# A change to a kernel

A Trainium2 kernel in raw Bass. Each change is traced through the code before it is run; then its result is given, and at the end why.

## The inputs

From the reference program:

~~~python
kernel_name = 'mk_macaron_d2_jaxref_r8_45e3f5'
~~~

The reference program's inputs, by name, type and shape:

~~~text
L0_attn_x: float32 [1, 1024, 256]
L0_attn_Wq: float32 [256, 256]
L0_attn_bq: float32 [256]
L0_attn_Wk: float32 [256, 256]
L0_attn_bk: float32 [256]
L0_attn_Wv: float32 [256, 256]
L0_attn_bv: float32 [256]
L0_attn_Wo: float32 [256, 256]
L0_attn_bo: float32 [256]
L0_ffn_gate_w: float32 [2, 256]
L0_ffn_w_gate: float32 [2, 1024, 256]
L0_ffn_w_up: float32 [2, 1024, 256]
L0_ffn_w_down: float32 [2, 256, 1024]
L1_attn_in_proj_w: float32 [1344, 256]
L1_attn_conv_w: float32 [768, 1, 4]
L1_attn_conv_b: float32 [768]
L1_attn_dt_bias: float32 [64]
L1_attn_A_log: float32 [64]
L1_attn_D: float32 [64]
L1_attn_norm_w: float32 [512]
L1_attn_out_proj_w: float32 [256, 512]
L1_ffn_rw1: float32 [256, 128]
L1_ffn_rw2: float32 [128, 8]
L1_ffn_w1: float32 [8, 256, 1024]
L1_ffn_b1: float32 [8, 1024]
L1_ffn_w2: float32 [8, 1024, 256]
L1_ffn_b2: float32 [8, 256]
~~~

## The kernel

This version passes the check below. Parts that the changes do not touch are left out, as marked.

~~~python
from contextlib import ExitStack
import concourse.bass as bass
from concourse import mybir
F32 = mybir.dt.float32
F16 = mybir.dt.float16
BF16 = mybir.dt.bfloat16
I32 = mybir.dt.int32
U32 = mybir.dt.uint32
ALU = mybir.AluOpType
ACT = mybir.ActivationFunctionType
AX = mybir.AxisListType
P = 128
T = 1024
D = 256
NT = T // P
KD = D // P
FF = 1024
CF = FF // P
E0, E1 = 2, 8
# ... lines 20 to 22 left out
SLAB = KD * FF + CF
BANK = 512
SLABS = 4
H0, DK = 16, 16
INTER, STATE, NH, HD = 512, 128, 64, 8
CONV_K = 4
# ... lines 29 to 31 left out
class Count:
    def __init__(self, sem, base):
        self.sem, self.base = sem, base
    def __call__(self, value):
        return self.sem, value + self.base
class Chain:
    def __init__(self, eng, sem):
        self.eng, self.sem, self.n = eng, sem, 0
# ... lines 40 to 43 left out
class Region:
    def __init__(self, tensor, size):
        self.tensor, self.size, self.at = tensor, size, 0
    def take(self, shape, dt, parts=P):
        n = 1
        for s in shape:
            n *= s
        width = {F32: 4, I32: 4, U32: 4, F16: 2, BF16: 2}[dt]
        size = (n * width + 31) // 32 * 32
        assert self.at + size <= self.size, ("region is full", self.at + size, self.size)
        ap = self.tensor[0:parts, self.at // 4:(self.at + size) // 4]
        if dt != F32:
            ap = ap.bitcast(dt)
        self.at += size
        ap = ap[:, 0:n]
        if len(shape) > 1:
            names = "abcd"[:len(shape)]
            ap = ap.rearrange(f"p ({' '.join(names)}) -> p {' '.join(names)}", **dict(zip(names, shape)))
        return ap
# ... lines 63 to 75 left out
    for _ in range(n):
        eng.matmul(c.bank(bank), c.ones16[:, :], wide, start=True, stop=True)
def layernorm_stage(c, src, XN, stored=None):
# ... lines 79 to 89 left out
    order, ready, combine = src["order"], src["ready"], src["combine"]
    tok = lambda t: slice(t * P, (t + 1) * P)
    def dve(eng):
        for i in range(NT + 3):
# ... lines 94 to 99 left out
            if i < NT:
# ... lines 101 to 103 left out
                eng.wait_ge(*ready(i))
# ... lines 105 to 147 left out
    return dict(dve=dve, act=act, pe=pe, pool=pool, xn=s_xn, hi=s_hi, lo=s_lo)
def split_weights(c, jobs, stage, hi_engine=None, lo_engine=None, after=None):
    chunks = []
    for src, hi, lo in jobs:
# ... lines 152 to 159 left out
    def sync(eng):
        for i, (src, hi, lo, a, w) in enumerate(chunks):
            if i < 2 and after is not None:
                eng.wait_ge(*after)
            if i >= 2:
                eng.wait_ge(*s_lo(i - 1))
            eng.dma_start(stage[0:src.shape[0], i % 2, 0:w], src[:, a:a + w]).then_inc(s_in[i % 2].sem, 16)
    def hi_part(eng):
        for i, (src, hi, lo, a, w) in enumerate(chunks):
# ... lines 169 to 177 left out
    def lo_step(eng, i):
        src, hi, lo, a, w = chunks[i]
# ... lines 180 to 185 left out
    def fetch(eng, i):
        src, hi, lo, a, w = chunks[i]
        eng.dma_start(stage[0:src.shape[0], i % 2, 0:w], src[:, a:a + w]).then_inc(s_in[i % 2].sem, 16)
    def begin(eng):
        if after is not None:
            eng.wait_ge(*after)
        fetch(eng, 0)
        fetch(eng, 1)
    def chunk(eng, i):
        eng.wait_ge(*s_in[i % 2](16 * (i // 2 + 1)))
        src, hi, lo, a, w = chunks[i]
        eng.tensor_copy(hi[:, a:a + w], stage[0:src.shape[0], i % 2, 0:w]).then_inc(s_hi.sem, 1)
# ... lines 198 to 202 left out
        return dict(begin=begin, chunk=chunk, done=s_lo, count=len(chunks))
    progs = {"sync": sync, hi_engine: hi_part}
    if hi_engine != lo_engine:
        progs[lo_engine] = lo_part
    return dict(progs, done=s_lo, count=len(chunks))
def first_weights(c, A, raw, router, router_raw, mats):
# ... lines 209 to 212 left out
    def sync(eng):
        for i, (src, hi, lo) in enumerate(mats):
            for j in range(4):
                at = slice(j * size // 4, (j + 1) * size // 4)
                eng.dma_start(raw[:, i, at], src[:, at]).then_inc(s_in[i].sem, 16)
# ... lines 218 to 222 left out
        for i, (src, hi, lo) in enumerate(mats):
# ... lines 224 to 226 left out
        for i, (src, hi, lo) in enumerate(mats):
            eng.wait_ge(*s_hi(i + 2))
            eng.tensor_tensor(lo, raw[:, i, :], hi, ALU.subtract).then_inc(s_lo.sem, 1)
    return dict(sync=sync, router_dve=router_dve, act=act, dve=dve, done=s_lo, count=1 + len(mats))
def moe_stage(c, src, E, TOPK, NB, gated, W, region, meanwhile=None, weights_act=None, weights_dve=None, weights_sync=None):
# ... lines 232 to 255 left out
    before = region.take([E], F32)
# ... lines 257 to 266 left out
    at = region.at
    h = region.take([2, FF], F32)
    end = region.at
    region.at = at
# ... lines 271 to 273 left out
    region.at = end
# ... lines 275 to 307 left out
    s_h1 = n("h1", NB if gated else 2 * NB)
# ... lines 309 to 320 left out
    s_xd = c.sem("x_rows", NT)
# ... lines 322 to 329 left out
    def pe(eng):
        L["pe"](eng)
        for ready in W["router_ready"]:
            eng.wait_ge(*ready)
# ... lines 334 to 397 left out
        def first(b, p):
# ... lines 399 to 408 left out
            ins.then_inc(s_h1.sem, 1)
        def first_turned(b, p, q, first_use=False):
# ... lines 411 to 414 left out
            for j in range(CF):
# ... lines 416 to 421 left out
                if j % half == half - 1:
                    ins.then_inc(s_h1.sem, 1)
# ... lines 424 to 447 left out
        for ready in W["block_ready"]:
            eng.wait_ge(*ready)
# ... lines 450 to 495 left out
    def act(eng):
        L["act"](eng)
        if not gated:
            W["bias_act"](eng)
            for s in range(HALVES):
                eng.wait_ge(*s_hid(s + 1))
                eng.activation(hid[:, s * BANK:(s + 1) * BANK], c.bank(s), ACT.Gelu).then_inc(s_hida.sem, 1)
        eng.wait_ge(*s_d(1))
        eng.activation(ex[:, :, :], lg[:, :, :], ACT.Exp).then_inc(s_ex.sem, 1)
# ... lines 505 to 509 left out
        def block_act(b, p):
            eng.wait_ge(*s_h1(b + 1))
            eng.activation(h[:, p, :], c.banks(0, 2), ACT.Silu).then_inc(s_a.sem, 1)
        def block_gelu(b, p, s, first_use=False):
            if not first_use:
                eng.wait_ge(*s_hl(2 * b - 2))
            for q in range(2):
                eng.wait_ge(*s_h1(2 * b + q + 1))
                for j in range(q * CF // 2, (q + 1) * CF // 2):
                    ins = eng.activation(h[:, p, j * P:(j + 1) * P], c.banks(2 * p, 2)[:, j * P:(j + 1) * P], ACT.Gelu,
                                         bias=slabs[s][:, KD * FF + j:KD * FF + j + 1])
# ... lines 521 to 545 left out
        else:
# ... lines 547 to 555 left out
            for s in range(HALVES):
                eng.activation(coefT[:, s * BANK:(s + 1) * BANK], c.bank(2 + s)[0:2 * E, :], ACT.Copy).then_inc(s_cfc.sem, 1)
# ... lines 558 to 568 left out
        ins = eng.tensor_tensor(mk[:, 0, :, :], cand[:, :, :], over_e(sm[:, :, 1]), ALU.is_equal)
# ... lines 570 to 711 left out
    def combine_first(eng, t):
# ... lines 713 to 715 left out
        ins = eng.scalar_tensor_tensor(c.X[:, t, :], yg[t][:, 0, :], wkh[:, 0, t:t + 1], c.X[:, t, :], ALU.mult, ALU.add)
        ins.then_inc(s_xd.sem if TOPK == 1 else s_add.sem, 1)
    def combine_second(eng, t):
        eng.wait_ge(*s_add(t + 1))
        eng.scalar_tensor_tensor(c.X[:, t, :], yg[t][:, 1, :], wkh[:, 1, t:t + 1], c.X[:, t, :], ALU.mult, ALU.add)\
            .then_inc(s_xd.sem, 1)
    def pool(eng):
        L["pool"](eng)
        if not gated:
            W["bias_pool"](eng)
        def slab_in(b):
            if b >= SLABS:
                eng.wait_ge(*s_h(2 * (b - SLABS) + 2))
            eng.indirect_dma_start(slabs[b % SLABS], None, W["slab_rows"], bass.IndirectOffsetOnAxis(ap=widx[:, b:b + 1], axis=0))\
                .then_inc(s_w1[b % SLABS].sem, 16)
        if not gated:
            eng.wait_ge(*s_wi(1))
            for ready in W["slab_ready"]:
                eng.wait_ge(*ready)
# ... lines 735 to 753 left out
        for b in (2, 3):
            if not gated:
# ... lines 756 to 758 left out
        for b in range(NB):
            if b + 4 < NB:
                if not gated:
                    slab_in(b + SLABS)
# ... lines 763 to 766 left out
    def sync(eng):
        if weights_sync is not None:
            weights_sync(eng)
        for p in range(2):
            eng.wait_ge(*s_ys[p](16 * ((NB + 1 - p) // 2)))
        rows = c.y_dram[1:1 + T * TOPK, :].rearrange("(k t p) d -> t p k d", k=TOPK, t=NT)
# ... lines 773 to 779 stand in the diff
    s_g = n("g", 1)
    s_gz = n("gz", 2)
    s_c = n("c", 1)
# ... lines 783 to 787 left out
    gb = region.take([E1, CF], F32)
    gz = region.take([E1, CF, 2], F16)
    cbT = region.take([2, E1], F32)
    b2s = region.take([D], F32, parts=E1)
    def store_w1(eng):
        eng.wait_ge(*w1_split["done"](w1_split["count"]))
        rows = A["w1_rows"].rearrange("(e p) c -> p e c", p=P)
        for i, w in enumerate((w1_h, w1_l)):
            w = w.bitcast(F32).rearrange("p (e c) -> p e c", e=E1)
            for a in (0, E1 // 2):
                part = slice(a, a + E1 // 2)
                eng.dma_start(rows[:, part, i * KD * FF // 2:(i + 1) * KD * FF // 2], w[:, part, :]).then_inc(s_rows.sem, 16)
        eng.dma_start(A["w1_rows"][:, KD * FF:KD * FF + CF], A["b1slab"]).then_inc(s_rows.sem, 16)
    def sync(eng):
        for w in after:
            eng.wait_ge(*w)
        eng.dma_start(rw2, A["rw2"]).then_inc(s_in.sem, 16)
        eng.dma_start(gb[:, :, :], A["b1col"].rearrange("p (e c) -> p e c", e=E1)).then_inc(s_in.sem, 16)
        eng.dma_start(b2s, A["b2"]).then_inc(s_in.sem, 16)
        eng.dma_start(cb[E1:2 * E1, :], A["b2"]).then_inc(s_in.sem, 16)
        for w in w2_stored:
            eng.wait_ge(*w)
        half = w2_h.shape[1] // 2
        for a in (0, half):
            for dst, src in ((w2_h, "w2h_dram"), (w2_l, "w2l_dram")):
                eng.dma_start(dst[:, a:a + half], A[src][:, a:a + half]).then_inc(s_w2.sem, 16)
# ... lines 814 to 821 left out
    def bias_pe(eng):
        eng.wait_ge(*s_gz(2))
        eng.wait_ge(*s_w2(64))
        for a in range(KD):
            for e in range(E1):
                i = 0
                for j in range(CF):
                    at = e * CF * D + j * D + a * P
                    for w in (w2_h, w2_l):
                        col = 2 * (a * E1 + e)
                        ins = eng.matmul(c.bank(6)[:, col:col + 2], w[:, at:at + P], gz[:, e, j, :], start=(i == 0), stop=(i == 2 * CF - 1))
                        i += 1
        ins.then_inc(s_c.sem, 1)
# ... lines 835 to 839 left out
    def bias_dve(eng):
        eng.wait_ge(*s_c(1))
        sums = c.bank(6)[:, 0:2 * KD * E1].rearrange("p (a e l) -> p a e l", a=KD, l=2)
        eng.tensor_reduce(cbT[:, :, :], sums, AX.X, ALU.add).then_inc(s_ct.sem, 1)
    def bias_add(eng):
        eng.wait_ge(*s_cr(1))
        eng.tensor_tensor(cb[0:E1, :], c.bank(7)[0:E1, 0:D], b2s, ALU.add).then_inc(s_cb.sem, 1)
# ... lines 847 to 854 left out
CHUNKS = 20
# ... lines 856 to 872 left out
    out, at = [], 0
    p, i = divmod(g + M_LEAD, NS)
    if 0 <= p < PAIRS:
        at = sum(M_STEPS[:i])
# ... lines 877 to 884 left out
def attention_stage(c, src, A, region, mats, mats_ready, stage, stage_free, before_heads):
# ... lines 886 to 889 left out
    at = region.at
    XN = region.take([NT, D], F32)
    region.at = at
# ... lines 893 to 897 left out
    spent.at = region.size
    qs, ks = ([x[:, i, :] for i in range(STACKS - 1)] + [spent.take([T], F16)] for x in (qs, ks))
    at = region.at
    qk = {m: tuple(region.take([KD, T], F16) for _ in range(2)) for m in ("wq", "wk")}
    end = region.at
    region.at = at
    pt = region.take([RING, 4, BANK], F32)
    region.at = max(end, region.at)
    at = region.at
# ... lines 907 to 910 left out
    region.at = at
    maskf = region.take([4, P], F32)
    bv = region.take([D], F32)
    region.at = end
    bias = region.take([2, KD], F32)
# ... lines 916 to 925 left out
    s_c = n("c", 16 * 4)
# ... lines 927 to 951 left out
    s_wl = c.sem("split_lo", CHUNKS)
# ... lines 953 to 955 left out
    s_xd = c.sem("x_rows", NT)
    PROJ = [(m, e, s) for e in range(KD) for m in ("wk", "wq") for s in range(T // BANK)]
    ORDER = {"wq": (0, 0, 1), "wk": (0, 1, 0)}
    def stacks(eng, p, part=None):
# ... lines 960 to 966 left out
    def sync(eng):
        eng.wait_ge(*src["done"](src["count"]))
        eng.dma_start(bias[:, :, :], A["bqk"].rearrange("p (a b) -> p a b", a=2)).then_inc(s_c.sem, 16)
        eng.dma_start(bv[:, :], A["bv"]).then_inc(s_c.sem, 16)
        eng.dma_start(bo[:, :], A["bo"]).then_inc(s_c.sem, 16)
        eng.dma_start(maskf[:, :, :], A["causal"].rearrange("p (a b) -> p a b", a=4)).then_inc(s_c.sem, 16)
        def max_rows(p, s):
            eng.wait_ge(*s_mt(2 * p + s + 1))
            rows = A["max_dram"][p, s].rearrange("a r -> (a r)")
            eng.dma_start(rows.rearrange("(c b r) -> b c r", b=4, r=32), mt[:, s, :]).then_inc(s_ms[s].sem, 16)
            eng.wait_ge(*s_ms[s](16 * (p + 1)))
            rows = rows.rearrange("(a j y q) -> a j y q", j=2, y=2, q=2 * P)
            for j in range(2):
                row = qs[p % STACKS][64 * j + MAX_ROW:64 * j + MAX_ROW + 1, :].rearrange("o (y g q) -> o y g q", y=2, g=2)
                eng.dma_start(row[:, :, s], rows[0:1, j]).then_inc(s_mr[p % 2].sem, 16)
        for e in range(KD):
            for j, m in enumerate(("wk", "wq")):
                eng.wait_ge(*s_pl(4 * e + 2 * j + 2))
                for g, part_ in enumerate(ORDER[m]):
                    eng.dma_start(A[m + "_dram"][g, e * P:(e + 1) * P, :], qk[m][part_][:, e, :]).then_inc(s_pd[e].sem, 16)
            if e == 0:
                eng.wait_ge(*s_pd[0](16 * 6))
                eng.wait_ge(*s_m(1))
                stacks(eng, 0)
        eng.wait_ge(*s_pd[1](16 * 6))
        for p in range(PAIRS):
            for s in range(2):
                max_rows(p, s)
# ... lines 995 to 1139 left out
    def act(eng):
        L["act"](eng)
        eng.wait_ge(*s_c(64))
# ... lines 1143 to 1165 left out
    def dve(eng):
        L["dve"](eng)
        link = c.dve_link
        eng.wait_ge(*s_c(64))
# ... lines 1170 to 1256 left out
        for t in range(HALF):
# ... lines 1258 to 1263 left out
            for s in range(2):
                u = GROUPS[s][t]
                eng.tensor_tensor(c.X[:, u, :], c.bank(2 * (t // 2) + s)[:, t % 2 * D:(t % 2 + 1) * D], c.X[:, u, :], ALU.add).then_inc(s_xd.sem, 1)
    def pool(eng):
        L["pool"](eng)
        before_heads(eng)
        eng.wait_ge(*s_c(64))
# ... lines 1271 to 1277 left out
        def w2_in(h, p):
            eng.dma_start(stage[:, p, 0:W2_CHUNK], A["w2"][:, bass.ds(h * W2_CHUNK, W2_CHUNK)]).then_inc(s_wi[p].sem, 16)
        def split_w2(h, p, first_use=False):
# ... lines 1281 to 1283 left out
            eng.tensor_tensor(w2h[:, p, :], stage[:, p, 0:W2_CHUNK], zero32[:, :].to_broadcast([P, W2_CHUNK]), ALU.add).then_inc(s_wh.sem, 1)
            eng.wait_ge(*s_wh(h + 1))
            eng.tensor_tensor(w2l[:, p, :], stage[:, p, 0:W2_CHUNK], w2h[:, p, :], ALU.subtract).then_inc(s_wl.sem, 1)
            eng.wait_ge(*s_wl(h + 1))
# ... lines 1288 to 1304 left out
    return dict(pe=pe, act=act, dve=dve, pool=pool, sync=sync, done=s_xd, count=NT,
                order=[GROUPS[s][t] for t in range(HALF) for s in range(2)], ready=lambda i: s_xd(i + 1), combine=[], idle_bank=5,
# ... lines 1307 to 1324 left out
def attention_scratch():
    return dict(w2h_dram=(P, CHUNKS * W2_CHUNK, F16), w2l_dram=(P, CHUNKS * W2_CHUNK, F16), wq_dram=(3, H0 * DK, T, F16), wk_dram=(3, H0 * DK, T, F16), max_dram=(PAIRS, 2, P, 32, F16))
NX = (INTER + 2 * STATE) // P
XC = NX * P
DT_MAX = 100.0
LEVELS = 7
PAIRS_T = NT // 2
# ... lines 1332 to 1338 stand in the diff
    out = first[:lead]
# ... lines 1340 to 1346 stand in the diff
    wl = take([LEVELS + 1, NT, NH], F32)
    ub = take([LEVELS, NT, NH], F32)
    wd = take2([NT, NH], F32)
    etot = take2([NT, NH], F32)
# ... lines 1351 to 1373 stand in the diff
    gd = re.rearrange("p a t h -> p (a t h)").rearrange("p (t s) -> p t s", s=P)
    region2.at = at
    RING = 4
    xw = take2([RING, 2, INTER], F32)
    gm = take2([RING, 2, P], F32)
    x7 = take2([2, INTER], F32)
    S = take2([2, INTER], F32)
    Se = take2([INTER], F32)
    y0 = take2([INTER], F32)
    y = take2([2, INTER], F32)
    sg = take2([2, INTER], F32)
# ... lines 1385 to 1390 stand in the diff
    L = layernorm_stage(c, src, XN)
    UNITS = level_units(3)
    at_unit = {u: i for i, u in enumerate(UNITS)}
# ... lines 1394 to 1397 left out
    s_c = n("c", 16 * 6)
    s_w = n("w", 16 * 6)
    s_dp = n("dp", 1)
    s_dn = n("dn", 1)
    s_de = n("de", 1)
    s_dl = n("dl", 1)
    s_al = n("al", 1)
    s_a = n("aa", 1)
    s_xc = n("xc", NX)
    s_t0 = n("t0", NX)
    s_cv = n("cv", NX)
    s_si = n("si", NX)
    s_tb = n("tb", len(TABLES))
    s_te = n("te", len(TABLES))
    s_wl = n("wl", LEVELS + 1)
    s_tp = n("tp", 2 * 5)
    s_tc = n("tc", 2 * 5)
# ... lines 1415 to 1441 left out
    s_xd = c.sem("x_rows", NT)
    BX_AT = {-1: (0,), 0: (1,), 1: (2,), 5: (3,), 7: (4,), 12: (5,), 14: (6,)}
    def after_unit(i):
        out = []
        for p in range(PAIRS_T):
            for j in range(2):
# ... lines 1448 to 1457 stand in the diff
            for dst, name in zip(parts, ("w2h_dram", "w2l_dram")):
                eng.dma_start(dst.rearrange("p k n -> p (k n)"), A[name][:, off:off + size]).then_inc(s_w.sem, 16)
# ... lines 1460 to 1465 stand in the diff
        xT = (c.XTh, c.XTl)
        eng.wait_ge(*s_w(16 * 6))
        eng.wait_ge(*L["lo"](NT))
        for t in range(NT):
            i = 0
            for k in range(KD):
                for x, w in three(xT, (wt_h, wt_l)):
                    ins = eng.matmul(c.bank(6)[:, t * NH:(t + 1) * NH], x[:, k, t * P:(t + 1) * P], w[:, k, :],
# ... lines 1474 to 1509 stand in the diff
            ins = eng.matmul(c.bank(t // 4)[:, (t % 4) * P:(t % 4 + 1) * P], bb[:, tok], cc[:, tok], start=True, stop=True)
        ins.then_inc(s_gp.sem, 1)
        for i in range(4):
            eng.wait_ge(*s_si(i + 3))
            turned(i + 1, v[:, i, :])
        def bx(t):
# ... lines 1516 to 1518 left out
            else:
                eng.wait_ge(*s_tc(2))
# ... lines 1521 to 1545 left out
        def turn(t):
# ... lines 1547 to 1549 left out
            for g in range(INTER // P):
                ins = eng.transpose(c.bank(6)[:, g * P:(g + 1) * P], y[:, t % 2, g * P:(g + 1) * P], c.ident[:, :])
            ins.then_inc(s_yt.sem, 1)
        def output(t):
            eng.wait_ge(*s_ye(t + 1))
            eng.wait_ge(*s_wo(1))
            if t:
                eng.wait_ge(*s_xd(t))
            for g in range(INTER // P):
                ins = eng.matmul(c.bank(7)[:, 0:D], yT[:, g, :], wo[:, g, :], start=(g == 0), stop=(g == INTER // P - 1))
            ins.then_inc(s_o.sem, 1)
        todo = dict(gate=gate, turn=turn, out=output)
# ... lines 1562 to 1567 stand in the diff
            unit(i)
            for t in BX_AT.get(i, ()):
                bx(t)
            for what, t in after_unit(i):
                todo[what](t)
        for i in range(NU, NU + 4):
            for what, t in after_unit(i):
                todo[what](t)
# ... lines 1576 to 1582 stand in the diff
    def act(eng):
# ... lines 1584 to 1593 stand in the diff
            ch = CHANNELS[i]
            eng.wait_ge(*s_xc(i + 1))
            eng.activation(dest(i), c.banks(2 * (i % 3), 2), ACT.Identity, bias=conv[:, ch, CONV_K:CONV_K + 1],
                           scale=conv[:, ch, CONV_K - 1:CONV_K]).then_inc(s_t0.sem, 1)
        def decay(j):
            m, k = TABLES[j]
            dst = {"end": wl[:, k, :, :], "all": etot[:, :, :]}[m] if m != "base" else ub[:, k, :, :]
            eng.wait_ge(*s_tb(j + 1))
            eng.activation(dst, c.bank(6 + j % 2).rearrange("p (t h) -> p t h", h=NH), ACT.Exp).then_inc(s_te.sem, 1)
        def silu(i):
            eng.wait_ge(*s_cv(i + 1))
            eng.activation(dest(i), dest(i), ACT.Silu).then_inc(s_si.sem, 1)
        def turned(i):
            for q in range(2):
                eng.wait_ge(*s_tp(2 * i + q + 1))
# ... lines 1609 to 1637 stand in the diff
                eng.wait_ge(*s_y(t - 1))
            eng.activation(sg[:, t % 2, :], c.bank(5), ACT.Silu).then_inc(s_sg.sem, 1)
        def turn(t):
            eng.wait_ge(*s_y(t + 1))
            if t:
                eng.wait_ge(*s_sq(t))
            eng.activation(sq[:, :], y[:, t % 2, :], ACT.Square, scale=INTER ** -0.5, accum_out=ss[:, 0, t:t + 1]).then_inc(s_sq.sem, 1)
# ... lines 1645 to 1648 left out
        todo = dict(gate=gate, turn=turn, out=lambda t: None)
# ... lines 1650 to 1652 left out
    def dve(eng):
        L["dve"](eng)
        link = c.dve_link
        over_t = lambda i: vec[:, i, :].unsqueeze(1).to_broadcast([P, NT, NH])
        def dest(i):
            return (bb, cc)[i] if i < 2 else v[:, i - 2, :]
        def convolve(i):
            ch = CHANNELS[i]
            eng.wait_ge(*s_t0(i + 1))
            ps = c.banks(2 * (i % 3), 2)
            for k in range(CONV_K - 2, -1, -1):
                back = CONV_K - 1 - k
                ins = eng.scalar_tensor_tensor(dest(i)[:, back:T], ps[:, 0:T - back], conv[:, ch, k:k + 1],
                                               dest(i)[:, back:T], ALU.mult, ALU.add)
                if k:
                    link(ins)
            ins.then_inc(s_cv.sem, 1)
        eng.wait_ge(*s_c(16 * 6))
# ... lines 1671 to 1682 stand in the diff
        eng.wait_ge(*s_gd(1))
        eng.tensor_reduce(gl[:, :], gd[:, :, :], AX.X, ALU.add).then_inc(s_gl.sem, 1)
        def state_x(t):
            if t == 0:
                eng.wait_ge(*s_wl(1))
                eng.wait_ge(*s_tc(10))
# ... lines 1689 to 1691 left out
            eng.tensor_tensor(heads(x7[:, t % 2, :]), heads(xt[:, t, :]), spread(wl[:, LEVELS, t, :]), ALU.mult).then_inc(s_x7.sem, 1)
# ... lines 1693 to 1698 left out
        def decayed(i):
            p, k = UNITS[i]
            t = 2 * p
            eng.wait_ge(*s_wl(LEVELS + 1 - k))
            if i >= RING:
                eng.wait_ge(*s_pu(i - RING + 1))
            eng.tensor_tensor(heads(xw[:, i % RING, 0, :]), heads(xt[:, t, :]), spread(wl[:, k, t, :]), ALU.mult).then_inc(s_xa.sem, 1)
        def base(i):
            p, k = UNITS[i]
            if k == LEVELS - 1:
# ... lines 1709 to 1716 stand in the diff
        def finish(t):
            eng.wait_ge(*s_pu(at_unit[(t // 2, 0)] + 1))
            eng.wait_ge(*s_y0(t + 1))
# ... lines 1720 to 1726 left out
        def output(t):
            eng.wait_ge(*s_o(t + 1))
            eng.wait_ge(*s_rs(t + 1))
            eng.scalar_tensor_tensor(c.X[:, t, :], c.bank(7)[:, 0:D], ss[:, 1, t:t + 1], c.X[:, t, :], ALU.mult, ALU.add)\
                .then_inc(s_xd.sem, 1)
# ... lines 1732 to 1736 left out
        for i in range(NU + 4):
# ... lines 1738 to 1740 left out
            if i < NU:
                base(i)
# ... lines 1743 to 1757 left out
                output(t)
    def pool(eng):
        L["pool"](eng)
# ... lines 1761 to 1770 stand in the diff
        eng.tensor_tensor(wd[:, :, :], dt[:, :, :], gl[:, :].unsqueeze(2).to_broadcast([P, NT, NH]), ALU.mult).then_inc(s_wd.sem, 1)
        eng.wait_ge(*s_wd(1))
        eng.tensor_tensor(wd[:, :, :], wd[:, :, :], vec[:, 2, :].unsqueeze(1).to_broadcast([P, NT, NH]), ALU.add).then_inc(s_wd.sem, 1)
        def decayed(i):
            p, k = UNITS[i]
            t, slot = 2 * p, i % RING
            if i >= RING:
                eng.wait_ge(*s_pu(i - RING + 1))
# ... lines 1779 to 1784 stand in the diff
            if t:
                eng.wait_ge(*s_s(t + 1))
            eng.tensor_tensor(heads(Se[:, :]), heads(S[:, t % 2, :]), spread(etot[:, t, :]), ALU.mult).then_inc(s_se.sem, 1)
# ... lines 1788 to 1796 left out
        todo = dict(gate=diagonal, turn=rstd, out=lambda t: None)
        state(0)
        decayed(0)
        decayed(1)
# ... lines 1801 to 1811 stand in the diff
    w = v["L1_attn_in_proj_w"]
    cols = lambda m: m.T.reshape(KD, P, -1).transpose(1, 0, 2).reshape(P, -1)
    j = np.arange(P)
# ... lines 1815 to 1817 left out
    def table(m, k):
        if m == "all":
            return f(np.ones((P, P), bool))
        if m == "end":
            return f((s > l) & (s <= (l | (2 ** k - 1)))) if k else f((s == l + 1) & (l % 2 == 0))
        if k == 0:
            return f((s == l) | ((s == l - 1) & (l % 2 == 1)))
        start = (l >> (k + 1)) << (k + 1)
        return f(((l >> k) % 2 == 1) & (s >= start) & (s < start + 2 ** k))
    level = lambda k: f(((l >> k) % 2 == 1) & ((s >> k) % 2 == 0) & (s >> (k + 1) == l >> (k + 1)))
    return dict(
        mix_w=np.concatenate([cols(w[INTER:INTER + XC]), cols(w[:INTER]), cols(w[INTER + XC:])], 1),
        mix_o=v["L1_attn_out_proj_w"].T.reshape(INTER // P, P, D).transpose(1, 0, 2).reshape(P, -1),
        mix_conv=np.concatenate([v["L1_attn_conv_w"].reshape(NX, P, CONV_K), v["L1_attn_conv_b"].reshape(NX, P, 1)], 2)
        .transpose(1, 0, 2).reshape(P, -1),
        mix_vec=np.concatenate([row(v["L1_attn_dt_bias"]), row(v["L1_attn_A_log"]), row(v["L1_attn_D"])], 1),
        mix_norm=v["L1_attn_norm_w"].reshape(INTER // P, P).T,
        mix_tables=np.concatenate([table(m, k) for m, k in TABLES], 1),
        mix_levels=np.concatenate([level(k) for k in range(LEVELS)], 1),
    )
W1_FIRST = 13
def program(nc, A, out, stages="fafmsm"):
    with ExitStack() as stack:
        c = Ctx(nc, stack)
        psum = stack.enter_context(nc.psum_tensor("psum", [P, 8 * BANK], F32))
        c.bank = lambda i: psum[:, i * BANK:(i + 1) * BANK]
        c.banks = lambda i, n: psum[:, i * BANK:(i + n) * BANK]
# ... lines 1845 to 1850 left out
        widths = (NT * E0, NT * E1, 32, NT, E1 * E1, P, TOP2 * NT, 1, 1)
        iota = c.sb("iota", [P, sum(widths)], F32)
        cols = [iota[:, sum(widths[:i]):sum(widths[:i + 1])] for i in range(len(widths))]
        c.iota_e = {E: ap.rearrange("p (t e) -> p t e", e=E) for E, ap in zip((E0, E1), cols)}
        c.iota_b, c.step128, c.iota_p, c.row_ids, c.row_expert, c.row_spare = cols[2], cols[3], cols[5], cols[6], cols[7], cols[8]
        c.tri128 = cols[4].rearrange("p (a b) -> p a b", b=E1)
# ... lines 1857 to 1861 left out
        stage = c.sb("stage", [P, 2, 1024], F32)
        small = c.sb("small", [P, 512], F32)
        smallr = Region(small, 2048)
        size0 = 4 * 3 * E0 * KD * FF + 2048 + 672
        mem0 = c.sb("mem0", [P, size0 // 4], F32)
        mem1 = c.sb("mem1", [P, E1 * KD * FF], F32)
        mem2 = c.sb("mem2", [P, E1 * CF * D], F32)
        zero = mem1[:, 3 * E0 * KD * FF:3 * E0 * KD * FF + D]
# ... lines 1870 to 1884 left out
        w2_h, w2_l = (r2.take([E1 * CF * D], F16) for _ in range(2))
        rr_h, rr_l = (smallr.take([KD, P], F16) for _ in range(2))
        rw2 = smallr.take([E1], F32)
        router_raw = smallr.take([KD * E0], F32)
        flat = lambda ap: ap.rearrange("p a b -> p (a b)")
        mats_r = Region(mem2, 4 * E1 * CF * D)
        mats_r.at = mats_r.size - (3 * KD + 4) * D * 4
        mats_at = mats_r.at
        mats, mat_jobs = attention_weights(c, A, mats_r)
        raw = mem1[:, 0:3 * E0 * KD * FF].rearrange("p (i n) -> p i n", i=3)
        first = first_weights(c, A, raw, (flat(rg_h), flat(rg_l)), router_raw,
                              [(A["w_gate"], gate_h, gate_l), (A["w_up"], up_h, up_l), (A["w_down"], down_h, down_l)])
        split0 = split_weights(c, mat_jobs, stage, "act", "dve", after=first["done"](first["count"]))
        W0 = dict(gh=rg_h, gl=rg_l, router_ready=[first["done"](1)], first=[(gate_h, gate_l), (up_h, up_l)],
                  second=(down_h, down_l), block_ready=[first["done"](first["count"])], first_time=True, idle=8)
        progs = [dict(sync=first["sync"])]
        split1 = split_weights(c, [(A["rw1"], flat(rr_h), flat(rr_l)), (A["w1"], w1_h, w1_l)], stage,
                               after=split0["done"](split0["count"]))
        st = dict(order=list(range(NT)), ready=lambda i: s_x[i](16), combine=[])
        mixer_at = 0
        def w1_during(eng, b):
            if b == 0:
                split1["begin"](eng)
            if b < NB0 - 1:
                for i in range(b * W1_FIRST // (NB0 - 1), (b + 1) * W1_FIRST // (NB0 - 1)):
                    split1["chunk"](eng, i)
        def w1_rest(eng):
            for i in range(W1_FIRST, split1["count"]):
                split1["chunk"](eng, i)
        slabs = [r1.tensor[:, i * SLAB:(i + 1) * SLAB] for i in range(SLABS)]
        l1_ready = False
        for n, kind in enumerate(stages):
            if kind == "f":
                st = moe_stage(c, st, E0, TOP1, NB0, True, W0, Region(mem2, mats_at), w1_during if n == 0 else None,
# ... lines 1919 to 1921 left out
                W0 = dict(W0, first_time=False)
            elif kind == "m":
                if not l1_ready:
                    l1_ready = True
                    keep = Region(mem0, size0)
                    cb = keep.take([D], F32, parts=2 * E1)
                    mixer_at = keep.at
                    weights, W1 = l1_weights(c, A, stage, split1, w2_stored, w1_h, w1_l, w2_h, w2_l, rr_h, rr_l, rw2, cb, keep,
                                             [st["done"](st["count"]), split1["done"](split1["count"])], slabs)
                    progs.insert(w1_at, dict(sync=weights["store_w1"]))
                    progs.append(weights)
                    l1_at = keep.at
                reg = Region(mem0, size0)
                reg.at = l1_at
                st = moe_stage(c, st, E1, TOP2, NB1, False, W1, reg)
                W1 = dict(W1, bias_pe=lambda e: None, bias_act=lambda e: None, bias_dve=lambda e: None, bias_pool=lambda e: None,
                          bias_turn=lambda e: None, bias_add=lambda e: None, idle=16)
            elif kind == "a":
                st = attention_stage(c, st, A, Region(mem2, mats_at), mats, split0["done"](split0["count"]),
                                     stage, split1["done"](split1["count"]),
                                     w1_rest)
# ... lines 1943 to 1951 stand in the diff
            def _(eng):
                eng.dma_start(router_raw, A["gate"]).then_inc(s_const.sem, 16)
                eng.dma_start(c.ident[:, :], A["ident"]).then_inc(s_const.sem, 16)
                eng.dma_start(iota[:, :], A["iota"]).then_inc(s_const.sem, 16)
                eng.dma_start(stage[:, 0, 0:P], A["before"]).then_inc(s_const.sem, 16)
# ... lines 1957 to 1960 left out
                for g in progs:
                    if "sync" in g:
                        g["sync"](eng)
                for t in range(NT):
                    eng.wait_ge(*st["ready"](t))
# ... lines 1966 to 1968 left out
            def _(eng):
                for g in progs:
# ... lines 1971 to 1973 left out
            def _(eng):
# ... lines 1975 to 1979 left out
                eng.tensor_copy(c.before16[:, :], stage[:, 0, 0:P]).then_inc(s_z.sem, 1)
# ... lines 1981 to 1983 left out
                for g in progs:
                    if "dve" in g:
                        g["dve"](eng)
                for t in range(NT):
                    for part in st["combine"]:
                        part(eng, t)
            @block.tensor
            def _(eng):
                eng.wait_ge(*s_z(5))
                eng.wait_ge(*s_const(64))
                for g in progs:
# ... lines 1995 to 1997 left out
            def _(eng):
                eng.wait_ge(*s_z(5))
                for g in progs:
                    if "pool" in g:
                        g["pool"](eng)
def layouts(v):
# ... lines 2004 to 2007 left out
    io = np.concatenate([np.tile(np.arange(E0) - 16, NT), np.tile(np.arange(E1) - 16, NT), np.arange(32) * P, np.arange(NT) * P,
                         np.tril(np.full((E1, E1), P), -1).reshape(-1), j - (P - 1) / 2])
# ... lines 2010 to 2022 left out
        before=(j[:, None] < j[None, :]).astype(np.float32),
# ... lines 2024 to 2031 left out
def build(nc, arrays, stages="fafmsm"):
    A = {k: nc.dram_tensor(f"in_{k}", a.shape, mybir.dt.from_np(a.dtype), kind="ExternalInput").ap() for k, a in arrays.items()}
    scratch = dict(xn_dram=(T + 1, D, F32), y_dram=(TOP2 * T + 1 + NB1 * P, D, F32), w1_rows=(E1 * P, SLAB, F32), **attention_scratch())
    for k, (*shape, dt) in scratch.items():
        A[k] = nc.dram_tensor(k, tuple(shape), dt, kind="Internal").ap()
# ... lines 2037 to 2046 left out
~~~

## The check

Each version is built for the chip and then run in the instruction-level simulator with its race detector on. The run must end, and the outputs must be finite and agree with the reference within bounds. A version can fail by a data race, a semaphore race, a deadlock, NaN or inf, wrong values, a read of memory that it has not written, or a refusal by the build. The simulator fills memory that was never written with NaN and refuses most reads of bytes that still belong to an earlier tile.

## Change 1, to the kernel above

~~~diff
--- before.py
+++ after.py
@@ -773,7 +773,7 @@
         for t in range(NT):
             eng.dma_start(yg[t], rows[t]).then_inc(s_yg[t].sem, 16)
     return dict(pe=pe, act=act, dve=dve, pool=pool, sync=sync, done=s_xd, count=NT, order=list(range(NT)),
-                ready=lambda i: s_xd(i + 1), combine=[combine_first, combine_second][:TOPK], idle_bank=3, idle_before=28 if gated else 14)
+                ready=lambda i: s_xd(i + 1), combine=[combine_first, combine_second][:TOPK], begun=s_h1(1), idle_bank=3, idle_before=28 if gated else 14)
 def l1_weights(c, A, stage, w1_split, w2_stored, w1_h, w1_l, w2_h, w2_l, rr_h, rr_l, rw2, cb, region, after, slabs):
     n = lambda name, total: c.sem("bias_" + name, total)
     s_in = n("in", 16 * 4)
@@ -1332,7 +1332,7 @@
 MIX_W = (KD * XC, KD * INTER, KD * NH)
 CHANNELS = (4, 5, 0, 1, 2, 3)
 TABLES = [("end", LEVELS), ("all", 0)] + [(m, k) for k in range(LEVELS - 1, -1, -1) for m in ("base", "end")]
-TABLE_STEPS = (0, 0, 3, 4, 4, 5)
+TABLES_FIRST = 8
 def level_units(lead):
     first = [(p, k) for p in range(0, PAIRS_T, 2) for k in range(LEVELS - 1, -1, -1)]
     second = [(p, k) for p in range(1, PAIRS_T, 2) for k in range(LEVELS - 1, -1, -1)]
@@ -1340,7 +1340,7 @@
     for i in range(len(second)):
         out += first[lead + i:lead + i + 1] + second[i:i + 1]
     return out
-def mixer_stage(c, src, A, region, region2, stage, after):
+def mixer_stage(c, src, A, region, region2, stage, after, loads_at):
     n = lambda name, total: c.sem("mix_" + name, total)
     take, take2 = region.take, region2.take
     xt = take([NT, INTER], F32)
@@ -1351,23 +1351,23 @@
     bt = take2([NT, STATE], F32)
     cc = take2([T], F32)
     G = take2([NT, P], F32)
-    gmask = take2([LEVELS, P], F32)
     ss = take2([4, NT], F32)
     at = region2.at
     v = take2([4, T], F32)
     region2.at = at
     XN = take2([NT, D], F32)
     region2.at = at + 4 * 4 * T
+    assert region2.at >= loads_at
     bb = take2([T], F32)
     wx_h, wx_l = (take2([KD, XC], F16) for _ in range(2))
     wt_h, wt_l = (take2([KD, NH], F16) for _ in range(2))
     masks = take2([len(TABLES), P], F32)
+    vec = take2([3, NH], F32)
+    conv = take2([NX, CONV_K + 1], F32)
+    norm = take2([INTER // P], F32)
+    re = take2([2, NT, NH], F32)
     dt = take2([NT, NH], F32)
     a = take2([NT, NH], F32)
-    re = take2([2, NT, NH], F32)
-    conv = take2([NX, CONV_K + 1], F32)
-    vec = take2([3, NH], F32)
-    norm = take2([INTER // P], F32)
     gl = take2([NT], F32)
     end = region2.at
     r, e = re[:, 0, :, :], re[:, 1, :, :]
@@ -1385,6 +1385,7 @@
     yT = take2([INTER // P, P], F32)
     sq = take2([INTER], F32)
     region2.at = max(end, region2.at)
+    gmask = take2([LEVELS, P], F32)
     flat = stage[:, :, :].rearrange("p a b -> p (a b)")
     wg_h, wg_l = (flat[:, i * 512:(i + 1) * 512].bitcast(F16).rearrange("p (k n) -> p k n", k=KD) for i in range(2))
     wo = flat[:, 1024:2048].rearrange("p (g n) -> p g n", n=D)
@@ -1448,10 +1449,10 @@
                 f = at_unit[(p, 0)] + j
                 out += [(f - 1, "gate", 2 * p + j), (f + 1, "turn", 2 * p + j), (f + 2, "out", 2 * p + j)]
         return [(what, t) for at, what, t in out if at == i]
-    def sync(eng):
+    def prefetch(eng):
         for w in after:
             eng.wait_ge(*w)
-        eng.wait_ge(*src["done"](src["count"]))
+        eng.wait_ge(*src["begun"])
         base = E1 * CF * D
         for parts, size in (((wt_h, wt_l), MIX_W[2]), ((wx_h, wx_l), MIX_W[0]), ((wg_h, wg_l), MIX_W[1])):
             off = base + {MIX_W[0]: 0, MIX_W[1]: MIX_W[0], MIX_W[2]: MIX_W[0] + MIX_W[1]}[size]
@@ -1460,6 +1461,8 @@
         for dst, name in ((vec, "mix_vec"), (conv, "mix_conv"), (masks, "mix_tables"), (gmask, "mix_levels"), (wo, "mix_o")):
             eng.dma_start(dst, A[name].rearrange("p (a b) -> p a b", a=dst.shape[1])).then_inc(s_c.sem, 16)
         eng.dma_start(norm, A["mix_norm"]).then_inc(s_c.sem, 16)
+    def sync(eng):
+        eng.wait_ge(*s_c(16 * 6))
     three = lambda x, w: ((x[0], w[0]), (x[0], w[1]), (x[1], w[0]))
     def pe(eng):
         L["pe"](eng)
@@ -1474,36 +1477,38 @@
                                      start=(i == 0), stop=(i == 3 * KD - 1))
                     i += 1
         ins.then_inc(s_dp.sem, 1)
-        j = 0
-        for i, ch in enumerate(CHANNELS):
-            for _ in range(TABLE_STEPS[i - 1] if i else 0):
-                table(eng, j)
-                j += 1
+        def channels(i):
             if i >= 3:
                 eng.wait_ge(*s_cv(i - 2))
             for q in range(T // BANK):
                 m = 0
                 for k in range(KD):
                     for w, x in three((wx_h, wx_l), xT):
-                        ins = eng.matmul(c.bank(2 * (i % 3) + q), w[:, k, ch * P:(ch + 1) * P], x[:, k, q * BANK:(q + 1) * BANK],
-                                         start=(m == 0), stop=(m == 3 * KD - 1))
+                        ins = eng.matmul(c.bank(2 * (i % 3) + q), w[:, k, CHANNELS[i] * P:(CHANNELS[i] + 1) * P],
+                                         x[:, k, q * BANK:(q + 1) * BANK], start=(m == 0), stop=(m == 3 * KD - 1))
                         m += 1
             ins.then_inc(s_xc.sem, 1)
-        while j < len(TABLES):
+        for i in range(4):
+            channels(i)
+        for j in range(TABLES_FIRST // 2):
             table(eng, j)
-            j += 1
+        channels(4)
+        for j in range(TABLES_FIRST // 2, TABLES_FIRST):
+            table(eng, j)
+        channels(5)
         def turned(i, src):
             for q in range(2):
                 g = 2 * i + q
                 if g >= 2:
                     eng.wait_ge(*s_tc(g - 1))
                 else:
-                    eng.wait_ge(*s_te(len(TABLES) - 1 + g))
+                    eng.wait_ge(*s_te(TABLES_FIRST - 1 + g))
                 for b in range(4):
                     ins = eng.transpose(c.bank(6 + q)[:, b * P:(b + 1) * P], src[:, (4 * q + b) * P:(4 * q + b + 1) * P], c.ident[:, :])
                 ins.then_inc(s_tp.sem, 1)
+        eng.wait_ge(*s_si(1))
+        turned(0, bb)
         eng.wait_ge(*s_si(2))
-        turned(0, bb)
         eng.wait_ge(*s_cv(4))
         for t in range(NT):
             tok = slice(t * P, (t + 1) * P)
@@ -1562,6 +1567,8 @@
         eng.wait_ge(*s_ge(2))
         bx(0)
         for i, (p, k) in enumerate(UNITS):
+            for j in range(TABLES_FIRST + 2 * i, min(TABLES_FIRST + 2 * i + 2, len(TABLES))):
+                table(eng, j)
             if k == LEVELS - 1:
                 cs(2 * p)
                 cs(2 * p + 1)
@@ -1576,7 +1583,9 @@
     def table(eng, j):
         if j == 0:
             eng.wait_ge(*s_a(1))
-        if j >= 2:
+        if TABLES_FIRST <= j < TABLES_FIRST + 2:
+            eng.wait_ge(*s_tc(10))
+        elif j >= 2:
             eng.wait_ge(*s_te(j - 1))
         eng.matmul(c.bank(6 + j % 2), masks[:, j, :], a[:, :, :].rearrange("p t h -> p (t h)"), start=True, stop=True)\
             .then_inc(s_tb.sem, 1)
@@ -1584,10 +1593,6 @@
         L["act"](eng)
         eng.wait_ge(*s_c(16 * 6))
         eng.activation(vec[:, 1, :], vec[:, 1, :], ACT.Exp).then_inc(s_al.sem, 1)
-        eng.wait_ge(*s_dn(1))
-        eng.activation(e, e, ACT.Exp).then_inc(s_de.sem, 1)
-        eng.wait_ge(*s_de(1))
-        eng.activation(e, e, ACT.Ln, bias=1.0).then_inc(s_dl.sem, 1)
         def dest(i):
             return (bb, cc)[i] if i < 2 else v[:, i - 2, :]
         def tap(i):
@@ -1609,29 +1614,38 @@
                 src = c.bank(6 + q).rearrange("p (t n) -> p t n", t=4)
                 dst = bt[:, 4 * q:4 * q + 4, :] if i == 0 else xt[:, 4 * q:4 * q + 4, (i - 1) * P:i * P]
                 eng.activation(dst, src, ACT.Copy).then_inc(s_tc.sem, 1)
-        j = 0
-        for i in range(NX):
-            for _ in range(TABLE_STEPS[i - 1] if i else 0):
-                decay(j)
-                j += 1
-            tap(i)
-        while j < len(TABLES):
+        eng.wait_ge(*s_dn(1))
+        eng.activation(e, e, ACT.Exp).then_inc(s_de.sem, 1)
+        tap(0)
+        eng.wait_ge(*s_de(1))
+        eng.activation(e, e, ACT.Ln, bias=1.0).then_inc(s_dl.sem, 1)
+        tap(1)
+        tap(2)
+        for j in range(TABLES_FIRST // 2):
             decay(j)
-            j += 1
+            if j == 1:
+                tap(3)
+        for j in range(TABLES_FIRST // 2, TABLES_FIRST):
+            decay(j)
+            if j == TABLES_FIRST // 2 + 1:
+                tap(4)
         silu(0)
+        tap(5)
         silu(1)
+        turned(0)
         silu(2)
-        turned(0)
+        silu(3)
+        turned(1)
         eng.wait_ge(*s_gp(1))
         for q in range(2):
             eng.activation(G[:, 4 * q:4 * q + 4, :], c.bank(q).rearrange("p (t s) -> p t s", s=P), ACT.Copy).then_inc(s_ge.sem, 1)
-        silu(3)
-        turned(1)
         silu(4)
         turned(2)
         silu(5)
         turned(3)
         turned(4)
+        for j in range(TABLES_FIRST, len(TABLES)):
+            decay(j)
         def gate(t):
             eng.wait_ge(*s_gt(t + 1))
             if t >= 2:
@@ -1671,12 +1685,13 @@
         eng.wait_ge(*s_dp(1))
         link(eng.tensor_tensor(r, c.bank(6).rearrange("p (t h) -> p t h", h=NH), over_t(0), ALU.add))
         eng.scalar_tensor_tensor(e, r, -1.0, r, ALU.mult, ALU.min).then_inc(s_dn.sem, 1)
+        convolve(0)
         eng.wait_ge(*s_dl(1))
         link(eng.scalar_tensor_tensor(dt[:, :, :], r, 0.0, e, ALU.max, ALU.add))
         link(eng.tensor_scalar(dt[:, :, :], dt[:, :, :], 0.0, DT_MAX, ALU.max, ALU.min))
         eng.wait_ge(*s_al(1))
         eng.scalar_tensor_tensor(a[:, :, :], dt[:, :, :], -1.0, over_t(1), ALU.mult, ALU.mult).then_inc(s_a.sem, 1)
-        for i in range(NX):
+        for i in range(1, NX):
             convolve(i)
         eng.memset(ss[:, 2, :], -0.5)
         eng.memset(ss[:, 3, :], EPS)
@@ -1709,8 +1724,7 @@
                 eng.wait_ge(*s_cs(2 * p + 2))
             else:
                 eng.wait_ge(*s_pu(at_unit[(p, k + 1)] + 1))
-            if i == 0:
-                eng.wait_ge(*s_te(len(TABLES)))
+            eng.wait_ge(*s_te(TABLES.index(("base", k)) + 1))
             ps = c.banks(2 * (p % 2), 2).rearrange("p (h d) -> p h d", d=HD)
             u = ub[:, k, 2 * p:2 * p + 2, :].rearrange("p t h -> p (t h)")
             eng.tensor_tensor(ps, ps, spread(u), ALU.mult).then_inc(s_u.sem, 1)
@@ -1761,10 +1775,13 @@
         eng.wait_ge(*s_c(16 * 6))
         eng.tensor_tensor(wo, wo, norm.unsqueeze(2).to_broadcast([P, INTER // P, D]), ALU.mult).then_inc(s_wo.sem, 1)
         eng.wait_ge(*s_a(1))
-        for j, (m, k) in enumerate(TABLES):
+        def weigh(j):
+            m, k = TABLES[j]
             if m == "end":
                 eng.wait_ge(*s_te(j + 1))
                 eng.tensor_tensor(wl[:, k, :, :], wl[:, k, :, :], dt[:, :, :], ALU.mult).then_inc(s_wl.sem, 1)
+        for j in range(TABLES_FIRST):
+            weigh(j)
         eng.wait_ge(*s_ge(2))
         eng.tensor_tensor(gd[:, :, :], G[:, :, :], c.ident[:, :].unsqueeze(1).to_broadcast([P, NT, P]), ALU.mult).then_inc(s_gd.sem, 1)
         eng.wait_ge(*s_gl(1))
@@ -1779,6 +1796,7 @@
             eng.tensor_tensor(gm[:, slot, :, :], G[:, t:t + 2, :], gmask[:, k, :].unsqueeze(1).to_broadcast([P, 2, P]), ALU.mult)\
                 .then_inc(s_gm.sem, 1)
             eng.wait_ge(*s_tc(10))
+            eng.wait_ge(*s_wl(LEVELS + 1 - k))
             eng.tensor_tensor(heads(xw[:, slot, 1, :]), heads(xt[:, t + 1, :]), spread(wl[:, k, t + 1, :]), ALU.mult).then_inc(s_xb.sem, 1)
         def state(t):
             eng.wait_ge(*s_s(t + 1))
@@ -1801,11 +1819,13 @@
         for i in range(NU + 4):
             for t in BX_AT.get(i, ()):
                 state(t)
+            for j in range(TABLES_FIRST + 2 * i, min(TABLES_FIRST + 2 * i + 2, len(TABLES))):
+                weigh(j)
             if i + 2 < NU:
                 decayed(i + 2)
             for what, t in after_unit(i):
                 todo[what](t)
-    return dict(pe=pe, act=act, dve=dve, pool=pool, sync=sync, done=s_xd, count=NT,
+    return dict(prefetch=prefetch, pe=pe, act=act, dve=dve, pool=pool, sync=sync, done=s_xd, count=NT,
                 order=list(range(NT)), ready=lambda i: s_xd(i + 1), combine=[], idle_bank=4)
 def mixer_layouts(v):
     import numpy as np
@@ -1943,9 +1963,13 @@
                 w2_stored = st["w2_stored"]
                 w1_at = len(progs) + 1
             elif kind == "s":
+                st = mixer
+            if n + 1 < len(stages) and stages[n + 1] == "s":
                 reg = Region(mem0, size0)
                 reg.at = mixer_at
-                st = mixer_stage(c, st, A, reg, Region(mem1, 4 * E1 * KD * FF), stage, [split1["done"](split1["count"])])
+                mixer = mixer_stage(c, st, A, reg, Region(mem1, 4 * E1 * KD * FF), stage, [split1["done"](split1["count"])],
+                                    4 * SLABS * SLAB)
+                progs.append(dict(sync=mixer["prefetch"]))
             progs.append(st)
         with nc.Block() as block:
             @block.sync
~~~

### Trace

1. Hunks in order.
- `begun=s_h1(1)` is added to the MoE result.
- `TABLE_STEPS` becomes `TABLES_FIRST = 8`.
- `mixer_stage` gains `loads_at`. In mem1, `gmask` moves to the end, and `vec`, `conv`, `norm`, `re`, `dt`, `a` are reordered.
- `sync` splits into `prefetch` and a wait on `s_c(96)`.
- PE and Pool run tables 0..7 early and 8..15 inside the unit loop, and ACT runs 8..15 right after `turned(4)` (banks 6/7, `s_tb`, `s_te`, `s_wl`).
- `convolve(0)` moves up, and `base` waits per table.
- `program` builds the mixer one stage early and puts `prefetch` before the MoE's sync.

2. Does mem1 hold the new layout? It has 4*8*2*1024 = 65536 bytes.
- wd 2048, etot 4096, bt 8192, cc 12288, G 16384, ss 16512, v to 32896.
- `loads_at` = 4*4*2056 = 32896, so the assert holds with equality.
- bb 36992, wx 43136, wt 43648, masks (16*512) 51840, vec 52608, conv 52736, norm 52768, re 56864, dt 58912, a 60960, gl 60992.
- Overlay from 16512: xw 32896, gm 36992, x7 41088, S 45184, Se 47232, y0 49280, y 53376, sg 57472, yT 59520, sq 61568.
- gmask then ends at 65152, which fits with 384 bytes left.

3. Does the prefetch hit live bytes? The slabs end at byte 32896, and every loaded tile (wx, wt, masks, vec, conv, norm, gmask) starts at 36992 or later. The older owner there is w1, which `store_w1` reads by DMA. `s_h1(1)` needs slab 0, and `slab_in` is issued only after `for ready in W["slab_ready"]`. The gather reads the stored `w1_rows`, so slab_ready must cover `s_rows`; its contents are not printed. Given that, the chain is store, gather, matmul, `s_h1(1)`, prefetch.

4. `stage` receives wg and wo. Are its earlier users finished? The split1 chunks are covered by `after`. Attention's `split_w2` runs on Pool before that queue reaches this MoE's `slab_in`, and its steps wait on `s_wl(h + 1)`. `l1_weights` takes `stage` too, and some of its lines are left out. The printed bias code uses gb, gz, cbT and b2s among others, not `stage`. This stays the least visible part.

5. Can sync deadlock? Its order is weights, prefetch (waits for `s_h1(1)`), MoE sync, then mixer sync. The MoE's sync only fetches y rows after `s_ys`, and nothing before the first block needs it. `s_h1` holds its own base when `begun` is formed. The mixer is still created between the two MoE stages, so shared names such as `x_rows` keep their bases. Counts: three pairs give `s_w` 96; vec, conv, masks, gmask, wo and norm give `s_c` 96.

6. The load no longer waits for `src["done"]`. Is any mixer write now too early? After `L["act"]`, ACT's first write is vec, a prefetched tile. After `L["dve"]`, DVE's first stage write waits for `s_dp(1)`, after PE's `L["lo"](NT)`, so all rows are ready. After `L["pool"]`, Pool first writes wo in stage, then waits for `s_a(1)`. Outside the layernorm, all low mem1 and mem0 writes follow `L["lo"](NT)`.

7. Early schedule.
- PE runs channels 0, 1, 2; channel 3 needs `s_cv(1)`.
- ACT does Exp on e after `s_dn`, then tap(0). DVE's convolve(0) gives cv 1 before its `s_dl` wait. ACT's Ln follows tap(0), so no cycle forms.
- Tables 0..3 need `s_a(1)`, then `s_te(j-1)`. ACT decays 0, 1, tap(3), 2, 3.
- channels(4) needs cv 2, from tap(1). Tables 4..7 pair with decays 4, 5, tap(4), 6, 7. channels(5) needs cv 3.
- Bank 6 held the dt product, which DVE read before `s_a`.

8. Turns. `turned(0)` waits for te 7 on bank 6 (table 6) and te 8 on bank 7 (table 7). It needs only bb, so `s_si(1)` suffices; G then waits for si 2 and cv 4, and channel 3's banks 0/1 are free at cv 4. ACT now does turned(1) before copying G; PE issues G and then turned(1), with si 3 from silu(2) and tc 1, 2 from turned(0). Both advance.

9. Late tables. At i=0 PE runs tables 8 and 9, each after `s_tc(10)`: the last turns used bank 6 (tc 9) and bank 7 (tc 10). At i=1 table 10 waits for te 9, table 11 for te 10. At i=3 come 14 and 15; from i=4 the range is empty. ACT runs decay(8..15) straight after turned(4) and before any gate, so it depends on PE alone.

10. Are wl and ub ready when read? Unit order is (0,6),(0,5),(0,4),(0,3),(1,6),(0,2),(1,5),(0,1),(1,4),(0,0). `base` for k=3 waits for te 9 (PE i=0), k=2 for te 11 (i=1), k=1 for te 13 (i=2), k=0 for te 15 (i=3); their units are 3, 5, 7, 9. Pool weighs table 9 at i=0 (wl 5), and decayed(3) runs at i=1 with the new `s_wl` wait; decayed(5), at i=3, needs wl 6 from i=1. DVE's decayed waits on the same counts. Its lookahead is in omitted lines; a lookahead of two leaves no cycle with Pool's state(1), which needs only an earlier state.

11. Masks 8..15, `a` and dt now live longer. Who overwrites them?
- S and Se cover masks 0..6 only, and Pool has waited for te 8 before state(0).
- y0 covers masks 7..10. Unit (0,0) is index 9, so gate work for t=0 is at i=8, after Pool's weigh(15) at i=3 waited for te 16. The y0 writer is unprinted, though finish waits on `s_y0`.
- y covers masks 11..15, vec, conv, norm and the start of re; finish(0) needs unit 9, long after table 15.
- sg touches dt. ACT gate(0) needs PE's gate after unit 8, which needs Pool's decayed(8), queued behind weigh(15) on a FIFO engine.
- yT and sq reach `a` only after y.
- gmask is above sq, so it is never overlaid while units read it.

12. Banks 6/7 against turn and output: turn(0) at i=10 follows y, whose base(k=0) waited for te 15, the last read of bank 6. Output on bank 7 comes after ACT's gate and turn work, behind decay(15). The bank used by bx is unprinted; gate uses 5 and units use 0..3.

13. DVE's reorder: convolve(0) touches bb and banks 0/1, not r or e; the link before it orders r. gd reuses re after `s_a`, when r and e are finished.

14. No printed line gives a fault. The riskiest access is the prefetch into mem1 above the slabs while w1 is being stored; `eng.wait_ge(*src["begun"])` closes it through slab 0's gather. The remaining doubt is a possible use of `stage` in the omitted lines of `l1_weights` and DVE's lookahead. The forecast is that it passes.

Verdict before the run: it passes the check (chance of passing: 82 in 100).

### Result

The version passed the check. It also gave the right result on a Trainium2 chip.

## Why change 1 passed

A near version failed with a data race:

~~~text
RaceCondition: Single-core race (core 0)
READ(mem0) without proper synchronization with prior op WRITE(mem0) which is Pool instruction #373, but this READ is only synchronized with Pool instructions through #371.
Prior Instruction I-16749 :  PL TensorTensor wait:S[mix_te]>=12 out=[dt.float32@mem0_set+5376:[[12968, 128], [1, 512]]] in=[dt.float32@mem0_set+5376:[[12968, 128], [1, 512]], dt.float32@mem1_set+14216:[[16384, 128], [1, 512]]] op=AluOpType.mult  update:S[mix_wl]++1
[cut]
~~~

From that version to this one:

~~~diff
--- before.py
+++ after.py
@@ -1797,4 +1797,5 @@
                 .then_inc(s_gm.sem, 1)
             eng.wait_ge(*s_tc(10))
+            eng.wait_ge(*s_wl(LEVELS + 1 - k))
             eng.tensor_tensor(heads(xw[:, slot, 1, :]), heads(xt[:, t + 1, :]), spread(wl[:, k, t + 1, :]), ALU.mult).then_inc(s_xb.sem, 1)
         def state(t):
~~~

The riskiest place is Pool's `decayed`. It reads `wl[:, k, t + 1, :]`, which `weigh` writes on the same queue. Tables 8 to 15 are now weighed inside the unit loop, close to their readers.

`eng.wait_ge(*s_wl(LEVELS + 1 - k))` orders the two. Each `end` write raises `mix_wl` once, starting with `LEVELS`, so for k = 2 the wait asks for 6, which table 11 gives.

The near version differs only by lacking that line. Its message names a Pool write that waits for `mix_te` >= 12, which is `weigh(11)`, level 2. The reader is not named. Likely it is `decayed(5)`, unit (0, 2), run at i = 3, two trips after the write.

The same read stood in the earlier kernel. There all eight weighings preceded the `wd` instruction, and Pool waited for `s_wd(1)` before any `decayed`. That wait still covers tables 0 to 7 only.

The deciding rule comes from the message together with the one-line repair: the checker wants a semaphore between a Pool write and a later Pool read of the same bytes with no drain between. The Trainium skill's GPSIMD reference asks for one when a different core wrote the partitions. Here the printed write covers 128 partitions and the likely reader does too, so each core would reread its own share. Harm on a chip is not shown; no chip run of the near version is given.

The trace in hindsight. The forecast was right. Step 10 decided the level order: it placed table 11 at i = 1, `decayed(5)` at i = 3 with `mix_wl` 6, and named the new wait. It did not ask what orders Pool with itself, and step 14 ranked the prefetch as the riskiest access instead.

Step 2's total recounts to 65152 of 65536 bytes, and the message's `mem1_set+14216`, times 4, matches its `dt` start of 56864. Step 3 rested on the unprinted `slab_ready`, step 4 on unprinted lines of `l1_weights`, step 10 on DVE's lookahead, and steps 11 and 12 on the `y0` writer and the bank of `bx`. The pass settles these for the checker, and the separate chip run gave the right result.

To carry over. When writes on the Pool queue are moved from before a self-wait to after it, find for each same-queue reader the semaphore wait that now covers its write, and match its count to that write.
